# A change to a kernel

A Trainium2 kernel in raw Bass. Each change is traced through the code before it is run; then its result is given, and at the end why.

## The inputs

From the reference program:

~~~python
kernel_name = 'mk_decoder_postln_d1_seqx_r4_7e9924'
~~~

The reference program's inputs, by name, type and shape:

~~~text
x: float32 [4, 1024, 256]
ctx_1024: float32 [4, 77, 256]
L0_attn_w_q: float32 [256, 256]
L0_attn_w_k: float32 [256, 256]
L0_attn_w_v: float32 [256, 256]
L0_attn_w_o: float32 [256, 256]
L0_xattn_Wq: float32 [256, 256]
L0_xattn_bq: float32 [256]
L0_xattn_Wk: float32 [256, 256]
L0_xattn_bk: float32 [256]
L0_xattn_Wv: float32 [256, 256]
L0_xattn_bv: float32 [256]
L0_ffn_gate_w: float32 [256, 8]
L0_ffn_gate_b: float32 [8]
L0_ffn_w1: float32 [8, 256, 1024]
L0_ffn_b1: float32 [8, 1024]
L0_ffn_w2: float32 [8, 1024, 256]
L0_ffn_b2: float32 [8, 256]
~~~

## The kernel

This version passes the check below. Parts that the changes do not touch are left out, as marked.

~~~python
from contextlib import ExitStack
import numpy as np
import concourse.bass as bass
from concourse import mybir
F32, BF16 = mybir.dt.float32, mybir.dt.bfloat16
I32, U32 = mybir.dt.int32, mybir.dt.uint32
ALU, ACT, AX = mybir.AluOpType, mybir.ActivationFunctionType, mybir.AxisListType
P = 128
B, S, D = 4, 1024, 256
C = 77
CP = 96
H, HD = 16, 16
NE, F = 8, 1024
KD = D // P
TB = S // P
NT = B * TB
FT = F // P
NH = B * H
EPS = 1e-5
BETA = D ** -0.5
Q_PARTS = "hhhmml"
K_PARTS = "hmlhmh"
STACK = 16 * len(Q_PARTS)
FULL = STACK + 3
ROWS_E = B * S + P
FFN_TILES = 2 * NT + NE - 1
SPARE = FFN_TILES - 2 * NT
# ... lines 28 to 33 stand in the diff
    def __init__(self, sem, per=0, by=1, credit=0):
        self.sem, self.per, self.by, self.credit = sem, per, by, credit
    def value(self, it, k):
        return it * (self.per * self.by) + (k + self.credit) * self.by
    def wait(self, eng, it, k):
        v = self.value(it, k)
        if isinstance(v, int) and v <= 0:
            return
        eng.wait_ge(self.sem, v)
def settle(eng, sem):
    eng.sem_inc(sem, 1)
def build_program(nc, x, xT, wqT, wkT, wvT, woT, ctxT, cWqT, cbq, cWk, cbk, cWv, cbv,
# ... lines 46 to 49 left out
    g.cbv, g.gate_w, g.gate_b, g.w1, g.b1T, g.w2 = cbv, gate_w, gate_b, w1, b1T, w2
    g.b2, g.eye, g.lower, g.steps, g.out = b2, eye, lower, steps, out
    g.q_dram = nc.dram_tensor("q_stacks", [NH, STACK, S], BF16).ap()
# ... lines 53 to 58 stand in the diff
        g.ident = sb("ident", [P, P])
        g.ident_b = sb("ident_b", [P, P], BF16)
# ... lines 61 to 67 left out
        g.woT_sb = sb("woT_sb", [P, KD, D])
        g.b1_sb = sb("b1T_sb", [P, NE * FT])
        g.fold = sb("fold", [P, KD, B * C])
        g.fold_b = sb("fold_b", [1, B * C])
        g.cv = sb("cv", [CP, B, D])
# ... lines 73 to 81 stand in the diff
        g.made = sem("constants_made")
        g.settled = sem("settled").sem
        g.col = {}
        at = 0
# ... lines 86 to 89 left out
        with nc.sbuf_tensor("v_all", [P, NH, TB, HD], F32) as g.v_all:
# ... lines 91 to 95 left out
def project(nc, g):
    with ExitStack() as st:
        def sb(n, s, d=F32): return st.enter_context(nc.sbuf_tensor(n, s, d))
        def ps(n, s, d=F32): return st.enter_context(nc.psum_tensor(n, s, d))
        def sem(n, **kw): return Ticks(st.enter_context(nc.semaphore(n)), **kw)
        CH = 512
        NC = S // CH
        U = 2
        w_qk = sb("w_qk", [P, 2, KD, D])
        w_v = sb("w_v", [P, KD, D])
# ... lines 106 to 118 stand in the diff
        qk_in = sem("qk_in", by=16)
        v_in = sem("v_in", by=16)
        cross_in = sem("cross_in", by=16)
        x_in = [sem(f"x_in{u}", per=1, by=16 * KD) for u in range(U)]
        NQ = 4 * NC
        NV = TB // 2
        qk_done = sem("qk_done", per=U * NQ, credit=U * NQ)
        v_done = sem("v_done", per=U * NV, credit=U * NV)
        h_done = sem("h_done", per=U * NQ, credit=U * NQ)
# ... lines 128 to 137 left out
        with nc.Block() as block:
# ... lines 139 to 254 left out
            def _(pe):
# ... lines 256 to 259 left out
                with pe.Fori(0, B // U) as it:
                    for u in range(U):
# ... lines 262 to 269 left out
                        for n in range(u * NV, (u + 1) * NV):
                            v_out.wait(pe, it, n - 1)
                            for t in range(2):
                                tok = (2 * (n % NV) + t) * P
                                for k in range(KD):
                                    mm = pe.matmul(pv[n % 2][:, t * D:(t + 1) * D], xs[:, u, k, tok:tok + P],
# ... lines 276 to 278 left out
                for m in range(KD):
                    for k in range(KD):
                        mm = pe.matmul(pc[m][:, 0:B * C], c_w[:, 0, k, m * P:(m + 1) * P], c_x[:, k, :],
                                       start=k == 0, stop=k == KD - 1)
                    mm.then_inc(cross_mm.sem, 1)
                for m in range(KD):
                    cross_k.wait(pe, 0, KD)
                    for k in range(KD):
                        mm = pe.matmul(pc[m][:, 0:B * C], c_w[:, 1, k, m * P:(m + 1) * P], c_k[:, k, :],
# ... lines 288 to 290 left out
                for k in range(KD):
                    mm = pe.matmul(pv[0][0:1, 0:B * C], c_bq[:, k:k + 1], c_k[:, k, :],
                                   start=k == 0, stop=k == KD - 1)
                mm.then_inc(cross_mm.sem, 1)
                rest_done.wait(pe, B // U - 1, U * NQ)
                g.made.wait(pe, 0, 4)
                for b in range(B):
                    for k in range(KD):
                        pe.matmul(pq[b][0:C, 0:D], c_x[:, k, b * C:(b + 1) * C], c_w[:, 2, k, :],
# ... lines 300 to 546 stand in the diff
        def sb(n, s, d=F32): return st.enter_context(nc.sbuf_tensor(n, s, d))
        def ps(n, s, d=F32): return st.enter_context(nc.psum_tensor(n, s, d))
        def sem(n): return st.enter_context(nc.semaphore(n))
# ... lines 550 to 560 stand in the diff
        mv_a, mv_b = (sb(f"mv_{ph}", [P, TB, 2]) for ph in "AB")
        dev_a, dev_b = (sb(f"dev_{ph}", [P, TB]) for ph in "AB")
        rstd_a, rstd_b = (sb(f"rstd_{ph}", [P, TB]) for ph in "AB")
# ... lines 564 to 577 left out
        pos = sb("pos", [P, TB, NE])
        picked = sb("picked", [P, TB, NE])
# ... lines 580 to 593 stand in the diff
        max_done, rec_done, mixed, stat_2_done, aggr_2_done, norm_2_done = (
            sem("nr_max"), sem("rec"), sem("mixed"), sem("stat_2"), sem("aggr_2"), sem("norm_2"))
# ... lines 596 to 606 left out
        set_up, pads_ready, pads_at, pads_in, spare_in = (
            sem(n) for n in ("nr_set_up", "pads_ready", "pads_at", "pads_in", "spare_in"))
        def tile_at(b, t):
            return b * TB + t if 0 <= b < B and 0 <= t < TB else None
        with nc.Block() as block:
            @block.sync
# ... lines 613 to 618 stand in the diff
                            sp.wait_ge(added, TB * it)
                        settle(sp, payload_left)
                        sp.dma_start(x_sb, g.x.rearrange("(b t p) d -> p b t d", p=P, t=TB)[:, it]).then_inc(x_in, 16)
                    for h, late in ((1, 2), (0, 1)):
                        b = it - late
                        if 0 <= b < B:
                            sp.wait_ge(norm_2_done, b * TB + h * G + G)
                            sp.dma_start(g.x2_dram[0:B * S, :].rearrange("(b h t p) d -> p (b h) t d", p=P, t=G, h=2)[:, b * 2 + h],
                                         x2[:, h * G:h * G + G, :]).then_inc(x2_out[h], 16)
# ... lines 628 to 638 left out
                for e in range(NE):
                    row = sp.value_load(pad_i[0:1, e:e + 1], min_val=0, max_val=X_ROWS - P)
                    sp.dma_start(g.xe_dram[bass.ds(row, P), :], pad_rows[:, e, :]).then_inc(pads_in, 16)
                sp.wait_ge(pads_in, 16 * NE)
                for h in range(2):
                    sp.wait_ge(x2_out[h], 16 * B)
# ... lines 645 to 663 stand in the diff
                    if j:
                        pe.wait_ge(b_copied, j)
                    for k in range(KD):
                        mm = pe.transpose(pT_b[:, k, :], x1[:, j % TB, k * P:(k + 1) * P], g.ident[:, :])
                    mm.then_inc(b_turned, 1)
                def score(j):
                    pe.wait_ge(b_copied, j + 1)
                    if j:
                        pe.wait_ge(soft_done, j)
                    own = slice(j // TB * C, j // TB * C + C)
# ... lines 674 to 701 left out
                def ranks(b):
                    pe.wait_ge(route, routed(b, "both"))
                    flat = both[:, :, :].rearrange("p t e -> p (t e)")
# ... lines 705 to 713 left out
                for it in range(B + 2):
                    for tick in range(2 * TB):
# ... lines 716 to 723 left out
                        if (j := tile_at(it - 1, tick - 3)) is not None:
                            cross(j)
                        if (j := tile_at(it - 1, tick - 2)) is not None:
# ... lines 727 to 734 stand in the diff
                            keep_warm(2, TB * min(it, B))
                        if tick == 10 and 0 <= it - 2 < B:
# ... lines 737 to 753 stand in the diff
                        act.wait_ge(scored, j)
                    act.copy(turned_b[:, :, :], pT_b[:, :, :]).then_inc(b_copied, 1)
                def copy_2(j):
# ... lines 757 to 759 left out
                    act.copy(turned_c[:, :, :], pT_c[:, :, :]).then_inc(c_copied, 1)
# ... lines 761 to 767 left out
                def copy_p(j):
                    act.wait_ge(p_turned, j + 1)
                    if j:
                        act.wait_ge(crossed, j)
                    act.copy(prT[:, :], pPT[:, :]).then_inc(p_copied, 1)
# ... lines 773 to 778 stand in the diff
                    act.copy(pay[1][:, t, 0:D], x2[:, t]).then_inc(filled, 1)
                def gap_exp(b):
                    act.wait_ge(route, routed(b, "gap"))
                    act.activation(gap_e[:, :], gap[:, :], ACT.Exp).then_inc(gap_exped, 1)
                for it in range(B + 1):
                    for tick in range(2 * TB):
# ... lines 785 to 788 left out
                        if (j := tile_at(it - 1, tick - 1)) is not None:
                            soft(j)
                        if (j := tile_at(it - 2, tick - 2)) is not None:
# ... lines 792 to 801 stand in the diff
                    copy_2((B - 1) * TB + t)
                for t in range(TB):
# ... lines 804 to 806 left out
            def _(dve):
                def add(j):
                    b, t = divmod(j, TB)
                    dve.wait_ge(projected, j + 1)
# ... lines 811 to 908 left out
                def rows_and_weights(b):
# ... lines 910 to 925 left out
                    dve.reciprocal(first, gap[:, :]).then_inc(route, 1)
                    dve.wait_ge(route, routed(b, "w_first"))
                    dve.tensor_tensor(second, gap_e[:, :], first, ALU.mult).then_inc(route, 1)
# ... lines 929 to 931 left out
                    dve.tensor_copy(pos_i[:, :, :], pos_f[:, :, :]).then_inc(route, 1)
                dve.memset(eps[:, :], EPS).then_inc(set_up, 1)
# ... lines 934 to 942 stand in the diff
                            rec(j)
                        if (j := tile_at(it - 1, tick - 1)) is not None:
                            max_(j)
                        if (j := tile_at(it, tick - 4)) is not None:
# ... lines 947 to 971 left out
                        if 0 <= it - 2 < B:
# ... lines 973 to 978 left out
                            if tick == 11:
                                rows_and_weights(it - 2)
                dve.wait_ge(route, routed(B - 1, "pos_i"))
                tile_table(nc, dve, g, st, pad_i, x1, pads_at)
# ... lines 983 to 988 stand in the diff
                        if 0 <= (b := it - 1) < B:
                            pool.wait_ge(aggr_2_done, b * TB + h * G + G)
                            pool.tensor_tensor(dev_b[:, own], mv_b[:, own, 1], eps[:, 0:G], ALU.add).then_inc(var_2_done, 1)
# ... lines 992 to 1011 left out
def tile_table(nc, dve, g, st, pad_i, room, pads_at):
    def sb(n, s, d=F32): return st.enter_context(nc.sbuf_tensor(n, s, d))
    tabled = st.enter_context(nc.semaphore("tabled"))
    T = FFN_TILES
# ... lines 1016 to 1021 left out
    before = sb("before", [P, T])
    row = sb("row", [P, T])
# ... lines 1024 to 1051 left out
def experts(nc, g):
    U = 8
    IT = -(-FFN_TILES // U)
    XS = 4
    GT = 4
    NG = NT // GT
    with ExitStack() as st:
        def sb(n, s, d=F32): return st.enter_context(nc.sbuf_tensor(n, s, d))
        def ps(n, s, d=F32): return st.enter_context(nc.psum_tensor(n, s, d))
        def sem(n, **kw): return Ticks(st.enter_context(nc.semaphore(n)), **kw)
        b2_sb = sb("b2_sb", [P, NE, D])
# ... lines 1063 to 1069 stand in the diff
        y = [sb(f"y{i}", [P, D]) for i in range(2)]
        pX = [ps(f"pX{i}", [P, KD, P]) for i in range(2)]
        pH = [ps(f"pH{i}", [P, FT, P]) for i in range(2)]
        pY = [ps(f"pY{i}", [P, D]) for i in range(2)]
# ... lines 1074 to 1092 left out
        def over(eng, body):
            body(0)
            with eng.Fori(1, IT - 1) as it:
                body(it)
            body(IT - 1)
# ... lines 1098 to 1102 left out
        def rows(dram, n):
            return dram[n * GT * P:(n + 1) * GT * P, :].rearrange("(p t) d -> p t d", t=GT)
# ... lines 1105 to 1109 left out
                def load(it, tile):
                    row = number(sp, it, tile, 0)
                    if exists(it, tile - XS):
                        kept.wait(sp, it, tile - XS + 1)
                        settle(sp, settled_sp.sem)
                        turned.wait(sp, it, tile - XS + 1)
                        settle(sp, settled_sp.sem)
                    sp.dma_start(xg[tile % XS][:, :], g.xe_dram[bass.ds(row, P), :]).then_inc(x_in[tile % XS].sem, 16)
                for t in range(3):
                    load(0, t)
                def body(it):
                    for u in range(U):
                        if exists(it, u + 3):
                            load(it, u + 3)
# ... lines 1124 to 1159 left out
                def body(it):
                    for u in range(U):
                        if exists(it, u + 1):
                            up(it, u + 1)
                        if exists(it, u + 2):
                            turn_x(it, u + 2)
                        if exists(it, u):
                            down(it, u)
# ... lines 1168 to 1185 left out
                def body(it):
                    for u in range(U):
                        if exists(it, u + 2):
                            copy_x(it, u + 2)
                        if exists(it, u + 1):
                            relu(it, u + 1)
# ... lines 1192 to 1229 left out
                def body(it):
                    for u in range(U):
                        if exists(it, u + 2):
                            copy_w1(it, u + 2)
                            keep(it, u + 2)
                        if exists(it, u):
                            result(it, u)
# ... lines 1237 to 1263 left out
                def body(it):
                    for u in range(U):
                        if exists(it, u):
                            scatter(it, u)
# ... lines 1268 to 1311 left out
~~~

## The check

Each version is built for the chip and then run in the instruction-level simulator with its race detector on. The run must end, and the outputs must be finite and agree with the reference within bounds. A version can fail by a data race, a semaphore race, a deadlock, NaN or inf, wrong values, a read of memory that it has not written, or a refusal by the build. The simulator fills memory that was never written with NaN and refuses most reads of bytes that still belong to an earlier tile.

## Change 1, to the kernel above

~~~diff
--- before.py
+++ after.py
@@ -28,6 +28,8 @@
 X_ROWS = NE * ROWS_E + SPARE * P
 PAYLOAD = 260
 Y_ROWS = B * S + (NE + SPARE) * P
+PER = H // KD
+QC = S // 4
 class Shared:
     pass
 class Ticks:
@@ -53,6 +55,7 @@
     g.k_dram = nc.dram_tensor("k_stacks", [NH, STACK, S], BF16).ap()
     g.xe_dram = nc.dram_tensor("x_by_expert", [X_ROWS, PAYLOAD], F32).ap()
     g.x2_dram = nc.dram_tensor("x2", [Y_ROWS, D], F32).ap()
+    g.r_dram = nc.dram_tensor("reciprocals", [NH // PER, 4 * PER, QC], F32).ap()
     with ExitStack() as st:
         def sb(n, s, d=F32): return st.enter_context(nc.sbuf_tensor(n, s, d))
         def sem(n, **kw): return Ticks(st.enter_context(nc.semaphore(n)), **kw)
@@ -73,9 +76,13 @@
         g.neg_half = sb("neg_half", [P, TB])
         g.w1_sb = sb("w1_sb", [P, NE, KD, F])
         g.table = sb("table", [P, 2, FFN_TILES], I32)
-        g.attn = sb("attn", [P, NH, TB, HD])
-        g.x2_tiles = g.attn[:, :, :, :].rearrange("p h t d -> p (h t d)").rearrange("p (t d) -> p t d", d=D)
-        g.x2_in = sem("x2_in", by=16)
+        g.attn_t = sb("attn_t", [P, B, KD, S])
+        g.o_sums = [None, sb("o_sums1", [4 * PER, QC])]
+        g.o_recs = sb("o_recs", [4 * PER, QC])
+        g.flat = g.attn_t[:, :, :, :].rearrange("p b k s -> p (b k s)")
+        g.x2_tiles = g.flat.rearrange("p (t d) -> p t d", d=D)
+        g.o_back, g.sums_back, g.recs_stored, g.reps_in, g.rec_made, g.scaled, g.settled_dma = (
+            sem(n).sem for n in ("o_back", "sums_back", "recs_stored", "reps_in", "rec_made", "scaled", "settled_dma"))
         g.w1_in = sem("w1_in", by=16)
         g.w2_in = sem("w2_in", by=16)
         g.const_in = sem("const_in", by=16)
@@ -106,13 +113,14 @@
         xs = sb("xs", [P, U, KD, S])
         part = sb("part", [P, 4, 3, S], BF16)
         rest = sb("rest", [P, 4, CH])
-        c_x = sb("c_x", [P, KD, B * C])
-        c_w = sb("c_w", [P, 3, KD, D])
+        w1_room = g.w1_sb[:, :, :, :].rearrange("p e k f -> p (e k f)")
+        c_x = w1_room[:, 0:KD * B * C].rearrange("p (k n) -> p k n", k=KD)
+        c_w = w1_room[:, 1024:1024 + 3 * KD * D].rearrange("p (i k d) -> p i k d", i=3, k=KD)
         c_bk = sb("c_bk", [P, KD])
         c_bq = sb("c_bq", [P, KD])
         c_bv = sb("c_bv", [1, D])
-        c_k = sb("c_k", [P, KD, B * C])
-        zeros = g.attn[:, 0:D // (TB * HD)].rearrange("p h t d -> p (h t d)")
+        c_k = w1_room[:, 3072:3072 + KD * B * C].rearrange("p (k n) -> p k n", k=KD)
+        zeros = g.flat[:, 0:D]
         pq = [ps(f"pq{i}", [P, CH]) for i in range(4)]
         pv = [ps(f"pv{i}", [P, CH]) for i in range(2)]
         pc = [ps(f"pc{i}", [P, CH]) for i in range(2)]
@@ -300,247 +308,260 @@
                                   start=k == 0, stop=False)
                     pe.matmul(pq[b][0:C, 0:D], g.ones[0:1, 0:C], c_bv[:, :],
                               start=False, stop=True).then_inc(cross_mm.sem, 1)
+def reciprocals(dve, g, n, quarter):
+    if quarter == 0:
+        dve.wait_ge(g.sums_back, 16 * PER * (n + 1))
+        if n:
+            dve.wait_ge(g.recs_stored, 16 * n)
+    own = slice(quarter * QC // 4, (quarter + 1) * QC // 4)
+    dve.reciprocal(g.o_recs[:, own], g.o_sums[n % 2][:, own]).then_inc(g.rec_made, 1)
+def spread_recs(sp, g, n):
+    sp.wait_ge(g.rec_made, 4 * (n + 1))
+    sp.dma_start(g.r_dram[n], g.o_recs[:, :]).then_inc(g.recs_stored, 16)
+def load_reps(sp, g, n):
+    sp.wait_ge(g.recs_stored, 16 * (n + 1))
+    if n:
+        sp.wait_ge(g.scaled, n)
+        settle(sp, g.settled_dma)
+    for h in range(PER):
+        row = g.r_dram[n, 4 * h:4 * h + 4].rearrange("(o j) q -> o (j q)", o=1)
+        sp.dma_start(g.o_rep[HD * h:HD * (h + 1), :], row.to_broadcast([HD, S])).then_inc(g.reps_in, 16)
+def scale_heads(pool, g, n):
+    b, k = divmod(n, KD)
+    pool.wait_ge(g.o_back, 16 * PER * (n + 1))
+    pool.wait_ge(g.reps_in, 16 * PER * (n + 1))
+    pool.tensor_tensor(g.attn_t[:, b, k, :], g.attn_t[:, b, k, :], g.o_rep[:, :], ALU.mult).then_inc(g.scaled, 1)
 def attend(nc, g):
-    LEAD = 15
-    U = 4
-    UN = U * TB
-    IT = NH // U
+    PAIRS = NH * TB // 2
+    HP = TB // 2
+    LEAD = 2 * HP
+    RING = 4
     HALF = S // 2
     SCALE = float(HD) ** -0.5
     VW = 32
-    W1_PIECES = NE * KD // IT
-    g.w1_loads = IT
+    W1_PIECES = 1
+    g.w1_loads = NE * KD // W1_PIECES
     with ExitStack() as st:
         def sb(n, s, d=F32): return st.enter_context(nc.sbuf_tensor(n, s, d))
         def ps(n, s, d=F32): return st.enter_context(nc.psum_tensor(n, s, d))
-        def sem(n, **kw): return Ticks(st.enter_context(nc.semaphore(n)), **kw)
-        qs = [sb(f"qs{i}", [FULL, S], BF16) for i in range(U)]
-        ks = [sb(f"ks{i}", [FULL, S], BF16) for i in range(U)]
+        def sem(n): return st.enter_context(nc.semaphore(n))
+        o_dram = nc.dram_tensor("attention_out", [NH, P, QC], F32).ap()
+        m_dram = nc.dram_tensor("minus_maxima", [NH, 32, P], BF16).ap()
+        qs = [sb(f"qs{i}", [FULL, S], BF16) for i in range(RING)]
+        ks = [sb(f"ks{i}", [FULL, S], BF16) for i in range(RING)]
         vs = [sb(f"vs{i}", [P, TB, VW]) for i in range(2)]
         ex = [sb(f"ex{i}", [P, S]) for i in range(4)]
-        o_sb = [sb(f"o_sb{i}", [P, D]) for i in range(2)]
-        mx = [sb(f"mx{i}", [P, TB]) for i in range(2)]
-        neg = sb("neg", [P, TB])
+        o_sb = [sb(f"o_sb{i}", [P, QC]) for i in range(2)]
+        g.o_sums[0] = sb("o_sums0", [4 * PER, QC])
+        g.o_rep = sb("o_rep", [P, S])
+        neg = [sb(f"neg{i}", [P, TB]) for i in range(2)]
         left = sb("left", [P, TB])
-        minus = sb("minus", [P, TB])
-        neg_parts = [sb(f"neg_parts{i}", [P, 3, TB], BF16) for i in range(2)]
-        neg_rows = [sb(f"neg_rows{i}", [3 * TB, P], BF16) for i in range(2)]
-        rec = [sb(f"rec{i}", [P, TB]) for i in range(2)]
+        neg_parts = [sb(f"neg_parts{i}", [P, 32], BF16) for i in range(2)]
+        neg_turned = [sb(f"neg_turned{i}", [P, 32], BF16) for i in range(2)]
         pa = [ps(f"pa{i}", [P, S]) for i in range(2)]
         pb = [ps(f"pb{i}", [P, HALF]) for i in range(2)]
-        po = [ps(f"po{i}", [P, HALF]) for i in range(2)]
-        loaded = [sem(f"loaded{i}", per=1, by=32) for i in range(U)]
-        rows_in = [sem(f"rows_in{i}", per=1, by=16) for i in range(U)]
-        a_done = sem("a_done", per=UN)
-        max_done = sem("max_done", per=UN)
-        POOL_OPS = 6
-        pool_step = sem("pool_step", per=POOL_OPS * U)
-        parts_t = sem("parts_t", per=U)
-        parts_out = sem("parts_out", per=U)
-        b_done = sem("b_done", per=2 * UN)
-        e_done = sem("e_done", per=2 * UN)
-        pv_done = sem("pv_done", per=UN)
-        o_out = sem("o_out", per=U)
-        o_t = sem("o_t", per=U)
-        rec_done = sem("rec_done", per=U)
-        norm_done = sem("norm_done", per=U)
+        po = ps("po", [P, QC])
+        loaded = [sem(f"loaded{i}") for i in range(RING)]
+        parts_stored = [sem(f"parts_stored{i}") for i in range(2)]
+        rows_in = [sem(f"rows_in{i}") for i in range(RING)]
+        o_stored = [sem(f"o_stored{i}") for i in range(2)]
+        a_done, max_done, b_done, e_done, pv_done = (sem(n) for n in ("a_done", "max_done", "b_done", "e_done", "pv_done"))
+        v_ready, neg_split, parts_t, o_out = sem("v_ready"), sem("neg_split"), sem("parts_t"), sem("o_out")
         set_up = sem("set_up")
-        def over(eng, body):
-            body(0)
-            with eng.Fori(1, IT - 1) as it:
-                body(it)
-            body(IT - 1)
-        def there(it, i):
-            return not isinstance(it, int) or 0 <= it * U + i < NH
+        settled_dma = g.settled_dma
         with nc.Block() as block:
             @block.sync
             def _(sp):
-                def load(it, i):
-                    b_done.wait(sp, it, 2 * TB * (i - U + 1))
-                    head = it * U + i
-                    sp.dma_start(qs[i % U][0:STACK, :], g.q_dram[bass.ds(head, 1)].rearrange("h r t -> (h r) t")
-                                 ).then_inc(loaded[i % U].sem, 16)
-                    sp.dma_start(ks[i % U][0:STACK, :], g.k_dram[bass.ds(head, 1)].rearrange("h r t -> (h r) t")
-                                 ).then_inc(loaded[i % U].sem, 16)
-                def rows(it, i):
-                    parts_out.wait(sp, it, i + 1)
-                    sp.dma_start(qs[i % U][STACK:FULL, :], neg_rows[i % 2][:, :]).then_inc(rows_in[i % U].sem, 16)
+                def load(i):
+                    if i >= RING:
+                        sp.wait_ge(b_done, 2 * TB * (i - RING + 1))
+                        settle(sp, settled_dma)
+                    sp.dma_start(qs[i % RING][0:STACK, :], g.q_dram[i]).then_inc(loaded[i % RING], 16)
+                    sp.dma_start(ks[i % RING][0:STACK, :], g.k_dram[i]).then_inc(loaded[i % RING], 16)
+                def store_parts(i):
+                    sp.wait_ge(parts_t, i + 1)
+                    sp.dma_start(m_dram[i].rearrange("c (q r) -> q c r", q=4),
+                                 neg_turned[i % 2][:, :]).then_inc(parts_stored[i % 2], 16)
+                def load_rows(i):
+                    sp.wait_ge(parts_stored[i % 2], 16 * (i // 2 + 1))
+                    sp.dma_start(qs[i % RING][STACK:FULL, :], m_dram[i, 0:3 * TB].rearrange("(a t) p -> a (t p)", a=3)
+                                 ).then_inc(rows_in[i % RING], 16)
+                def store_out(i):
+                    sp.wait_ge(o_out, i + 1)
+                    sp.dma_start(o_dram[i], o_sb[i % 2][:, :]).then_inc(o_stored[i % 2], 16)
+                def load_out(i):
+                    b, h = divmod(i, H)
+                    k, h = divmod(h, PER)
+                    sp.wait_ge(o_stored[i % 2], 16 * (i // 2 + 1))
+                    n = i // PER
+                    if h == 0 and n >= 2:
+                        sp.wait_ge(g.rec_made, 4 * (n - 1))
+                        settle(sp, settled_dma)
+                    by_dim = o_dram[i].rearrange("(j c) q -> c j q", j=4)
+                    sp.dma_start(g.attn_t[HD * h:HD * (h + 1), b, k, :].rearrange("c (j q) -> c j q", j=4), by_dim[0:HD]
+                                 ).then_inc(g.o_back, 16)
+                    sp.dma_start(g.o_sums[n % 2][4 * h:4 * h + 4, :], by_dim[HD]).then_inc(g.sums_back, 16)
                 for i in range(3):
-                    load(0, i)
-                rows(0, 0)
-                def body(it):
-                    for i in range(U):
-                        if there(it, i + 3):
-                            load(it, i + 3)
-                        if there(it, i + 1):
-                            rows(it, i + 1)
-                    sp.dma_start(g.w1_sb[:, :, :, :].rearrange("p e k f -> p (e k) f")[:, bass.ds(it * W1_PIECES, W1_PIECES)],
-                                 g.w1.rearrange("e (k p) f -> p (e k) f", p=P)[:, bass.ds(it * W1_PIECES, W1_PIECES)]
-                                 ).then_inc(g.w1_in.sem, 16)
-                over(sp, body)
+                    load(i)
+                store_parts(0)
+                load_rows(0)
+                for i in range(NH):
+                    if i + 3 < NH:
+                        load(i + 3)
+                    if i + 1 < NH:
+                        store_parts(i + 1)
+                    if i:
+                        store_out(i - 1)
+                    if i + 1 < NH:
+                        load_rows(i + 1)
+                    if i:
+                        load_out(i - 1)
+                    n, s = divmod(i, PER)
+                    if n and s == 2:
+                        spread_recs(sp, g, n - 1)
+                    if n and s == 3:
+                        load_reps(sp, g, n - 1)
+                    if PER <= i < PER + g.w1_loads:
+                        w = i - PER
+                        sp.dma_start(g.w1_sb[:, w // KD, w % KD, :], g.w1[w // KD, w % KD * P:(w % KD + 1) * P, :]
+                                     ).then_inc(g.w1_in.sem, 16)
+                store_out(NH - 1)
+                load_out(NH - 1)
             @block.gpsimd
             def _(pool):
                 one = g.ones[:, :]
-                set_up.wait(pool, 0, U + 3)
+                pool.wait_ge(set_up, RING + 4)
                 g.made.wait(pool, 0, 4)
-                def values(it, i):
-                    pv_done.wait(pool, it, TB * (i - 1))
-                    pool_step.wait(pool, it, POOL_OPS * i)
-                    pool.tensor_tensor(vs[i % 2][:, :, 0:HD],
-                                       g.v_all[:, bass.ds(it * U + i, 1)].rearrange("p h t d -> p (h t) d"),
-                                       one.rearrange("p (t d) -> p t d", t=TB), ALU.mult).then_inc(pool_step.sem, 1)
-                def split(it, i):
-                    max_done.wait(pool, it, TB * (i + 1))
-                    parts_t.wait(pool, it, i - 1)
-                    dst, src = neg_parts[i % 2], mx[i % 2][:, :]
-                    pool_step.wait(pool, it, POOL_OPS * i + 1)
-                    pool.tensor_tensor(neg[:, :], src, minus[:, :], ALU.mult).then_inc(pool_step.sem, 1)
-                    pool_step.wait(pool, it, POOL_OPS * i + 2)
-                    pool.tensor_tensor(dst[:, 0, :], neg[:, :], one[:, 0:TB], ALU.mult).then_inc(pool_step.sem, 1)
-                    pool_step.wait(pool, it, POOL_OPS * i + 3)
-                    pool.tensor_tensor(left[:, :], neg[:, :], dst[:, 0, :], ALU.subtract).then_inc(pool_step.sem, 1)
-                    pool_step.wait(pool, it, POOL_OPS * i + 4)
-                    pool.tensor_tensor(dst[:, 1, :], left[:, :], one[:, 0:TB], ALU.mult).then_inc(pool_step.sem, 1)
-                    pool_step.wait(pool, it, POOL_OPS * i + 5)
-                    pool.tensor_tensor(dst[:, 2, :], left[:, :], dst[:, 1, :], ALU.subtract).then_inc(pool_step.sem, 1)
-                values(0, 0)
-                split(0, 0)
-                def body(it):
-                    for i in range(U):
-                        if there(it, i + 1):
-                            values(it, i + 1)
-                            split(it, i + 1)
-                over(pool, body)
+                def values(i):
+                    if i >= 2:
+                        pool.wait_ge(pv_done, HP * (i - 1))
+                    pool.tensor_tensor(vs[i % 2][:, :, 0:HD], g.v_all[:, i], one.rearrange("p (t d) -> p t d", t=TB),
+                                       ALU.mult).then_inc(v_ready, 1)
+                def split(i):
+                    pool.wait_ge(max_done, TB * (i + 1))
+                    if i >= 2:
+                        pool.wait_ge(parts_t, i - 1)
+                    part = [neg_parts[i % 2][:, TB * a:TB * (a + 1)] for a in range(3)]
+                    src = neg[i % 2][:, :]
+                    pool.tensor_tensor(part[0], src, one[:, 0:TB], ALU.mult).then_inc(neg_split, 1)
+                    pool.wait_ge(neg_split, 4 * i + 1)
+                    pool.tensor_tensor(left[:, :], src, part[0], ALU.subtract).then_inc(neg_split, 1)
+                    pool.wait_ge(neg_split, 4 * i + 2)
+                    pool.tensor_tensor(part[1], left[:, :], one[:, 0:TB], ALU.mult).then_inc(neg_split, 1)
+                    pool.wait_ge(neg_split, 4 * i + 3)
+                    pool.tensor_tensor(part[2], left[:, :], part[1], ALU.subtract).then_inc(neg_split, 1)
+                values(0)
+                split(0)
+                for i in range(NH):
+                    if i + 1 < NH:
+                        split(i + 1)
+                        values(i + 1)
+                    n, s = divmod(i, PER)
+                    if n and s == 4:
+                        scale_heads(pool, g, n - 1)
             @block.tensor
             def _(pe):
-                def score_max(it, n):
+                def score_max(n):
                     i, t = divmod(n, TB)
                     if t == 0:
-                        loaded[i % U].wait(pe, it, i // U + 1)
-                    max_done.wait(pe, it, n - 1)
+                        pe.wait_ge(loaded[i % RING], 32 * (i // RING + 1))
+                    if n >= 2:
+                        pe.wait_ge(max_done, n - 1)
                     for half in range(2):
                         mm = pe.matmul(pa[n % 2][:, half * HALF:(half + 1) * HALF],
-                                       qs[i % U][0:STACK, t * P:(t + 1) * P],
-                                       ks[i % U][0:STACK, half * HALF:(half + 1) * HALF], start=True, stop=True)
-                    mm.then_inc(a_done.sem, 1)
-                def score_exp(it, n):
+                                       qs[i % RING][0:STACK, t * P:(t + 1) * P],
+                                       ks[i % RING][0:STACK, half * HALF:(half + 1) * HALF], start=True, stop=True)
+                    mm.then_inc(a_done, 1)
+                def score_exp(n):
                     i, t = divmod(n, TB)
                     if t == 0:
-                        rows_in[i % U].wait(pe, it, i // U + 1)
+                        pe.wait_ge(rows_in[i % RING], 16 * (i // RING + 1))
                     for half in range(2):
-                        e_done.wait(pe, it, 2 * n - 1 + half)
-                        pe.matmul(pb[half][:, :], ks[i % U][:, t * P:(t + 1) * P],
-                                  qs[i % U][:, half * HALF:(half + 1) * HALF], start=True, stop=True
-                                  ).then_inc(b_done.sem, 1)
-                def values(it, n):
-                    i, t = divmod(n, TB)
-                    if t == 0:
-                        pool_step.wait(pe, it, POOL_OPS * i + 1)
-                        norm_done.wait(pe, it, i - 1)
-                        parts_out.wait(pe, it, i + 1)
-                    e_done.wait(pe, it, 2 * n + 2)
-                    for j in range(4):
-                        mm = pe.matmul(po[i % 2][32 * j:32 * j + VW, 0:D], vs[i % 2][:, t, :],
-                                       ex[n % 4][:, j * D:(j + 1) * D], start=t == 0, stop=t == TB - 1,
-                                       tile_position=(0, 32 * j))
-                    mm.then_inc(pv_done.sem, 1)
-                def turn_output(it, i):
-                    o_out.wait(pe, it, i + 1)
-                    for t in range(2):
-                        mm = pe.transpose(po[i % 2][:, D + t * P:D + (t + 1) * P], o_sb[i % 2][:, t * P:(t + 1) * P],
-                                          g.ident[:, :])
-                    mm.then_inc(o_t.sem, 1)
-                def turn_parts(it, i):
-                    pool_step.wait(pe, it, POOL_OPS * (i + 1))
-                    norm_done.wait(pe, it, i - 1)
-                    pe.transpose(po[i % 2][0:3 * TB, 0:P // 2].bitcast(BF16),
-                                 neg_parts[i % 2][:, :, :].rearrange("p a t -> p (a t)"), g.ident_b[:, :]
-                                 ).then_inc(parts_t.sem, 1)
-                g.const_in.wait(pe, 0, 7)
-                g.made.wait(pe, 0, 4)
-                set_up.wait(pe, 0, U + 2)
-                for n in range(TB):
-                    score_max(0, n)
-                turn_parts(0, 0)
-                for n in range(TB, LEAD):
-                    score_max(0, n)
-                score_exp(0, 0)
-                def body(it):
-                    for n in range(UN):
-                        i, t = divmod(n, TB)
-                        if t == 2 and there(it, i - 1):
-                            turn_output(it, i - 1)
-                        if t == 5 and there(it, i + 1):
-                            turn_parts(it, i + 1)
-                        if there(it, (n + 1) // TB):
-                            score_exp(it, n + 1)
-                        values(it, n)
-                        if there(it, (n + LEAD) // TB):
-                            score_max(it, n + LEAD)
-                over(pe, body)
-                turn_output(IT, -1)
+                        if n:
+                            pe.wait_ge(e_done, 2 * n - 1 + half)
+                        pe.matmul(pb[half][:, :], ks[i % RING][:, t * P:(t + 1) * P],
+                                  qs[i % RING][:, half * HALF:(half + 1) * HALF], start=True, stop=True
+                                  ).then_inc(b_done, 1)
+                def sums(p):
+                    i, s = divmod(p, HP)
+                    if s == 0:
+                        pe.wait_ge(v_ready, i + 1)
+                        if i:
+                            pe.wait_ge(o_out, i)
+                    pe.wait_ge(e_done, 4 * p + 4)
+                    for n in (2 * p, 2 * p + 1):
+                        t = n % TB
+                        for j in range(4):
+                            mm = pe.matmul(po[32 * j:32 * j + VW, :], vs[i % 2][:, t, :],
+                                           ex[n % 4][:, j * QC:(j + 1) * QC], start=t == 0, stop=t == TB - 1,
+                                           tile_position=(0, 32 * j))
+                    mm.then_inc(pv_done, 1)
+                pe.wait_ge(set_up, RING + 4)
+                for n in range(2 * LEAD):
+                    score_max(n)
+                for p in range(PAIRS):
+                    score_exp(2 * p)
+                    if p:
+                        sums(p - 1)
+                    score_exp(2 * p + 1)
+                    if p + LEAD < PAIRS:
+                        score_max(2 * (p + LEAD))
+                        score_max(2 * (p + LEAD) + 1)
+                sums(PAIRS - 1)
             @block.scalar
             def _(act):
-                def exponentials(it, n):
+                def exponentials(n):
                     for half in range(2):
-                        b_done.wait(act, it, 2 * n + 1 + half)
-                        if half == 0:
-                            pv_done.wait(act, it, n - 3)
+                        act.wait_ge(b_done, 2 * n + 1 + half)
+                        if half == 0 and n >= 4:
+                            act.wait_ge(pv_done, (n - 4) // 2 + 1)
                         act.activation(ex[n % 4][:, half * HALF:(half + 1) * HALF], pb[half][:, :], ACT.Exp,
-                                       scale=SCALE).then_inc(e_done.sem, 1)
-                def take_output(it, i):
-                    pv_done.wait(act, it, TB * (i + 1))
-                    o_t.wait(act, it, i - 1)
-                    act.copy(o_sb[i % 2][:, :], po[i % 2][:, 0:D]).then_inc(o_out.sem, 1)
-                def take_parts(it, i):
-                    parts_t.wait(act, it, i + 1)
-                    rows_in[(i - 2) % U].wait(act, it, (i - 2) // U + 1)
-                    act.copy(neg_rows[i % 2][:, :], po[i % 2][0:3 * TB, 0:P // 2].bitcast(BF16)).then_inc(parts_out.sem, 1)
-                take_parts(0, 0)
-                def body(it):
-                    for n in range(UN):
-                        i, t = divmod(n, TB)
-                        exponentials(it, n)
-                        if t == 0 and there(it, i - 1):
-                            take_output(it, i - 1)
-                        if t == 5 and there(it, i + 1):
-                            take_parts(it, i + 1)
-                over(act, body)
-                take_output(IT, -1)
+                                       scale=SCALE).then_inc(e_done, 1)
+                def take_output(i):
+                    act.wait_ge(pv_done, HP * (i + 1))
+                    if i >= 2:
+                        act.wait_ge(o_stored[i % 2], 16 * (i // 2))
+                    act.copy(o_sb[i % 2][:, :], po[:, :]).then_inc(o_out, 1)
+                for p in range(PAIRS):
+                    exponentials(2 * p)
+                    if p and p % HP == 0:
+                        take_output(p // HP - 1)
+                    exponentials(2 * p + 1)
+                take_output(NH - 1)
             @block.vector
             def _(dve):
-                def maxima(it, n):
+                def maxima(n):
                     i, t = divmod(n, TB)
-                    if t == 0:
-                        pool_step.wait(dve, it, POOL_OPS * (i - 1))
-                    a_done.wait(dve, it, n + 1)
-                    dve.tensor_reduce(mx[i % 2][:, t:t + 1], pa[n % 2][:, :], AX.X, ALU.max).then_inc(max_done.sem, 1)
-                def normalise(it, i):
-                    o_t.wait(dve, it, i + 1)
-                    tile = po[i % 2][:, D:2 * D].rearrange("p (t j d) -> p t j d", t=2, j=4)
-                    r = rec[i % 2][:, :].rearrange("p (j t) -> p t j", j=4)
-                    dve.reciprocal(r, tile[:, :, :, HD]).then_inc(rec_done.sem, 1)
-                    rec_done.wait(dve, it, i + 1)
-                    dst = g.attn[:, bass.ds(it * U + i, 1)].rearrange("p h (j t) d -> p t (h j) d", j=4)
-                    dve.tensor_tensor(dst, tile[:, :, :, 0:HD],
-                                      r.rearrange("p t (j o) -> p t j o", o=1).to_broadcast([P, 2, 4, HD]),
-                                      ALU.mult).then_inc(norm_done.sem, 1)
-                for i in range(U):
-                    dve.memset(ks[i][STACK:FULL, :], 1.0).then_inc(set_up.sem, 1)
+                    if t == 0 and i >= 2:
+                        dve.wait_ge(neg_split, 4 * (i - 1))
+                    dve.wait_ge(a_done, n + 1)
+                    dve.tensor_reduce(neg[i % 2][:, t:t + 1], pa[n % 2][:, :], AX.X, ALU.max, negate=True
+                                      ).then_inc(max_done, 1)
+                def turn_parts(i):
+                    dve.wait_ge(neg_split, 4 * (i + 1))
+                    if i >= 2:
+                        dve.wait_ge(parts_stored[i % 2], 16 * (i // 2))
+                    dve.transpose(neg_turned[i % 2][:, :], neg_parts[i % 2][:, :]).then_inc(parts_t, 1)
+                for i in range(RING):
+                    dve.memset(ks[i][STACK:FULL, :], 1.0).then_inc(set_up, 1)
                 for i in range(2):
-                    dve.memset(vs[i][:, :, HD:VW], 1.0).then_inc(set_up.sem, 1)
-                dve.memset(minus[:, :], -1.0).then_inc(set_up.sem, 1)
-                for n in range(LEAD):
-                    maxima(0, n)
-                def body(it):
-                    for n in range(UN):
-                        i, t = divmod(n, TB)
-                        if there(it, (n + LEAD) // TB):
-                            maxima(it, n + LEAD)
-                        if t == 2 and there(it, i - 1):
-                            normalise(it, i - 1)
-                over(dve, body)
-                normalise(IT, -1)
+                    dve.memset(vs[i][:, :, HD:VW], 1.0).then_inc(set_up, 1)
+                for i in range(2):
+                    dve.memset(neg_parts[i][:, :], 0.0).then_inc(set_up, 1)
+                for n in range(2 * LEAD):
+                    maxima(n)
+                    if n == TB + 2:
+                        turn_parts(0)
+                for p in range(PAIRS):
+                    if p + LEAD < PAIRS:
+                        maxima(2 * (p + LEAD))
+                        maxima(2 * (p + LEAD) + 1)
+                    i, s = divmod(p, HP)
+                    if s == 0 and i + 1 < NH:
+                        turn_parts(i + 1)
+                    n, s = divmod(p, HP * PER)
+                    if n and HP + 2 <= s < HP + 6:
+                        reciprocals(dve, g, n - 1, s - HP - 2)
 def norm_route(nc, g):
     G = TB // 2
     with ExitStack() as st:
@@ -550,11 +571,11 @@
         x1 = sb("x1", [P, TB, D])
         x_sb = g.w2_sb[:, NE - 1]
         x2 = sb("x2_sb", [P, TB, D])
-        room = g.attn[:, :, :, :].rearrange("p h t d -> p (h t d)")
+        g.o_rep = x2[:, 0:S // D].rearrange("p t d -> p (t d)")
+        room = g.flat
         pad_rows = room[:, TB * PAYLOAD:(TB + NE + SPARE) * PAYLOAD].rearrange("p (e w) -> p e w", w=PAYLOAD)
         pay = [room[:, 0:TB * PAYLOAD].rearrange("p (t w) -> p t w", w=PAYLOAD), sb("pay1", [P, TB, PAYLOAD])]
-        at = sb("at", [P, D])
-        turned_a, turned_b, turned_c = (sb(f"turned_{ph}", [P, KD, P]) for ph in "ABC")
+        turned_b, turned_c = (sb(f"turned_{ph}", [P, KD, P]) for ph in "BC")
         pr = sb("pr", [P, CP])
         prT = sb("prT", [CP, P])
         stats_a, stats_b = (sb(f"stats_{ph}", [P, TB, 6]) for ph in "AB")
@@ -580,14 +601,14 @@
         pos_f = sb("pos_f", [P, 2, TB])
         pos_i = sb("pos_i", [P, 2, TB], I32)
         pad_i = sb("pad_i", [P, NE], I32)
-        pT_a, pT_b, pT_c = (ps(f"pT_{ph}", [P, KD, P]) for ph in "ABC")
+        pT_b, pT_c = (ps(f"pT_{ph}", [P, KD, P]) for ph in "BC")
         pO_a, pO_b = (ps(f"pO_{ph}", [P, D]) for ph in "AB")
         pS = ps("pS", [P, 512])
         pPT = ps("pPT", [CP, P])
         pG = ps("pG", [P, 3, TB, NE])
-        gathered, a_copied, b_copied, c_copied = sem("gathered"), sem("a_copied"), sem("b_copied"), sem("c_copied")
+        b_copied, c_copied = sem("b_copied"), sem("c_copied")
         soft_done, p_copied, filled, gap_exped = sem("soft_done"), sem("p_copied"), sem("filled"), sem("gap_exped")
-        a_turned, projected, b_turned, scored = sem("a_turned"), sem("projected"), sem("b_turned"), sem("scored")
+        projected, b_turned, scored = sem("projected"), sem("b_turned"), sem("scored")
         p_turned, crossed, c_turned, gated, counted = (
             sem("p_turned"), sem("crossed"), sem("c_turned"), sem("gated"), sem("counted"))
         added, stat_1_done, aggr_1_done, norm_1_done = sem("added"), sem("stat_1"), sem("aggr_1"), sem("norm_1")
@@ -613,6 +634,8 @@
             def _(sp):
                 def load_w2(e):
                     sp.dma_start(g.w2_sb[:, e], g.w2[e].rearrange("(f p) d -> p f d", p=P)).then_inc(g.w2_in.sem, 16)
+                spread_recs(sp, g, NH // PER - 1)
+                load_reps(sp, g, NH // PER - 1)
                 for it in range(B + 2):
                     if it < B:
                         if it:
@@ -645,19 +668,14 @@
                 sp.wait_ge(spare_in, 16)
             @block.tensor
             def _(pe):
-                def turn_a(j):
-                    pe.wait_ge(gathered, j + 1)
-                    if j:
-                        pe.wait_ge(a_copied, j)
-                    for k in range(KD):
-                        mm = pe.transpose(pT_a[:, k, :], at[:, k * P:(k + 1) * P], g.ident[:, :])
-                    mm.then_inc(a_turned, 1)
                 def proj(j):
-                    pe.wait_ge(a_copied, j + 1)
+                    b, t = divmod(j, TB)
+                    pe.wait_ge(g.scaled, KD * (b + 1))
                     if j:
                         pe.wait_ge(added, j)
                     for k in range(KD):
-                        mm = pe.matmul(pO_a[:, :], turned_a[:, k, :], g.woT_sb[:, k, :], start=k == 0, stop=k == KD - 1)
+                        mm = pe.matmul(pO_a[:, :], g.attn_t[:, b, k, t * P:(t + 1) * P], g.woT_sb[:, k, :],
+                                       start=k == 0, stop=k == KD - 1)
                     mm.then_inc(projected, 1)
                 def turn_1(j):
                     pe.wait_ge(norm_1_done, j + 1)
@@ -727,8 +745,6 @@
                             turn_p(j)
                         if (j := tile_at(it, tick - 3)) is not None:
                             proj(j)
-                        if (j := tile_at(it, tick - 2)) is not None:
-                            turn_a(j)
                         if tick == 0:
                             keep_warm(6, TB * min(it - 1, B))
                         if tick == 8:
@@ -737,17 +753,6 @@
                             ranks(it - 2)
             @block.scalar
             def _(act):
-                def gather(j):
-                    b, t = divmod(j, TB)
-                    if j:
-                        act.wait_ge(a_turned, j)
-                    act.copy(at[:, :].rearrange("p (h d) -> p h d", h=H), g.attn[:, b * H:(b + 1) * H, t, :]
-                             ).then_inc(gathered, 1)
-                def copy_a(j):
-                    act.wait_ge(a_turned, j + 1)
-                    if j:
-                        act.wait_ge(projected, j)
-                    act.copy(turned_a[:, :, :], pT_a[:, :, :]).then_inc(a_copied, 1)
                 def copy_1(j):
                     act.wait_ge(b_turned, j + 1)
                     if j:
@@ -773,6 +778,8 @@
                 def fill(j):
                     b, t = divmod(j, TB)
                     act.wait_ge(norm_2_done, j + 1)
+                    if j == 0:
+                        act.wait_ge(projected, TB + 1)
                     if b:
                         act.wait_ge(scattered[t], 32 * b)
                     act.copy(pay[0][:, t, 0:D], x2[:, t])
@@ -792,10 +799,6 @@
                             fill(j)
                         if (j := tile_at(it - 1, tick - 2)) is not None:
                             copy_p(j)
-                        if (j := tile_at(it, tick - 2)) is not None:
-                            copy_a(j)
-                        if (j := tile_at(it, tick - 1)) is not None:
-                            gather(j)
                         if tick == 11 and it >= 2:
                             gap_exp(it - 2)
                 for t in range(TB):
@@ -934,9 +937,11 @@
                 dve.memset(pay[1][:, :, D:PAYLOAD], 0.0).then_inc(set_up, 1)
                 dve.memset(pr[:, C:CP], 0.0).then_inc(set_up, 1)
                 dve.wait_ge(set_up, 3)
+                for quarter in range(4):
+                    reciprocals(dve, g, NH // PER - 1, quarter)
                 for it in range(B + 2):
                     if it == B:
-                        dve.wait_ge(gathered, B * TB)
+                        dve.wait_ge(projected, B * TB)
                         dve.tensor_copy(pad_rows[:, :, D].bitcast(I32), g.step_c[:, g.col["pads"]]).then_inc(pads_ready, 1)
                     for tick in range(2 * TB):
                         if (j := tile_at(it - 1, tick - 2)) is not None:
@@ -983,6 +988,7 @@
             @block.gpsimd
             def _(pool):
                 pool.wait_ge(set_up, 2)
+                scale_heads(pool, g, NH // PER - 1)
                 for it in range(B + 2):
                     for h in range(2):
                         own = slice(h * G, h * G + G)
@@ -1063,7 +1069,7 @@
         xg = [sb(f"xg{i}", [P, PAYLOAD]) for i in range(XS)]
         y_tag = [sb(f"y_tag{i}", [P, 2], I32) for i in range(XS)]
         xgT = [sb(f"xgT{i}", [P, KD, P]) for i in range(2)]
-        w1_e = [g.attn[:, (2 + i) * H:(3 + i) * H].rearrange("p h t d -> p (h t d)").rearrange("p (k f) -> p k f", k=KD)
+        w1_e = [g.flat[:, (2 + i) * KD * F:(3 + i) * KD * F].rearrange("p (k f) -> p k f", k=KD)
                 for i in range(2)]
         hT = [sb(f"hT{i}", [P, FT, P]) for i in range(2)]
         y_raw = sb("y_raw", [P, D])
~~~

### Trace

1. The hunks in order.
- Constants `PER = 8` and `QC = 256`; DRAM `r_dram` [8, 32, 256].
- `attn` becomes `attn_t` [P, 4, 2, 1024]. New are `o_sums[1]`, `o_recs`, `flat` and seven semaphores, among them `o_back`, `sums_back`, `recs_stored`, `reps_in`, `rec_made`, `scaled`.
- `project`: `c_x`, `c_w`, `c_k` move into `w1_sb`, and `zeros` into `flat`.
- Helpers `reciprocals`, `spread_recs`, `load_reps`, `scale_heads`.
- `attend` is unrolled: rings `qs`/`ks` of 4, one `po`, maxima through a DVE transpose and `m_dram`, output through `o_dram`.
- `norm_route`: `gather`, `turn_a`, `copy_a` go. `proj` reads `attn_t`, `o_rep` aliases `x2`, `fill(0)` waits on `projected`, and the last chunk 7 is scaled here.
- `experts`: `w1_e` views `flat`.

2. Aliases in `project`. `w1_room` has 8*2*1024 = 16384 floats. `c_x` takes 0..615, `c_w` 1024..2559, `c_k` 3072..3687, all disjoint. The first w1 load is at head 8 of the next block, behind heads already computed. `flat` has 8192 floats, as `attn` had. This closes.

3. Minus maxima. `neg_parts` is [128, 32]: 24 columns from the splits, 8 from `memset(..., 0.0)`. `pool.wait_ge(set_up, RING + 4)` needs 8; the increments are 4+2+2 = 8. The 32x32 block transpose gives row 32q+c, column r, and `"c (q r) -> q c r"` walks it in that order. Both sides hold 4096 elements. `m_dram[i, 0:24]` as (a t) p gives three rows of 1024, for partitions 96..98. The layout is right. `neg_turned[i % 2]` is rewritten after `parts_stored[i % 2] >= 16*(i//2)`, which for i=2 is head 0's store. Store i+2 is issued only after `load_rows(i)` waited, so each wait has one candidate DMA.

4. Pool chain. `left` is rewritten by head i+1 after `neg_split >= 4(i+1)+1`, past the previous fourth split. `neg[i % 2]` is reused after `4*(i-1)`, head i-2's four operations. This closes.

5. Do PE, ACT and DVE lock up? At p=4 (head 1), PE issues `score_exp(8)`, then `sums(3)`, which waits for `e_done` 16, met by tile 7. ACT then takes output 0 at `pv_done` 4, and `sums(4)` waits for `o_out` 1. DVE at p=4 does maxima 24 and 25, then `turn_parts(2)`; head 3 was loaded at sp i=0. At p=38, DVE needs tiles up to 93, head 11; `load(11)` is at sp i=8. For `spread_recs(0)` at sp i=10, `rec_made` 4 comes at DVE p=41, needing tile 99 of head 12, loaded at sp i=9. `score_exp(83)` is head 10, whose rows come at sp i=9. `scale_heads(0)` follows `values(13)` on Pool and needs reps from sp i=11, whose `store_parts(12)` uses `split(12)`, already issued. No cycle. The last trip p=255 issues no further maxima, and `sums(255)` follows.

6. PSUM. `pa` takes 4 banks, `pb` 2, `po` 1. The four column tiles of `po` lie in different quadrants, so each `start` clears only its own, as the Trainium skill's PSUM page describes. ACT reads `po` after `pv_done`; PE restarts it after `o_out`. This closes.

7. Output layout. Row 32j+c of `o_dram[i]` becomes c, j, q. `by_dim[0:16]` fills partitions 16h..16h+15, and `by_dim[16]`, the ones column, fills `o_sums` rows 4h..4h+3. `r_dram[n, 4h:4h+4]` flattens to 1024 reciprocals broadcast to 16 partitions. Values match the D order k*128+16h+d.

8. Ownership of `sums_back`. sp issues `g.o_sums[n % 2][4 * h:4 * h + 4, :]` with `.then_inc(g.sums_back, 16)` for each head. DVE does `dve.wait_ge(g.sums_back, 16 * PER * (n + 1))`, 128 for n=0. Can another DMA fill that count? At sp i=8 `load_out(7)` is issued; at i=9 `load_out(8)`. The latter waits for `o_stored[0] >= 80`, head 8's store, and its guard `if h == 0 and n >= 2` is false at n=1. sp does not wait for `load_out(7)`'s count on `sums_back`.

9. Is head 8's load perhaps ordered behind the DVE wait? DVE reaches it at p=38. Head 8's output is taken at ACT p=36, since `take_output(8)` runs at p = 4*9 = 36. Its store and load depend on `o_out` and `o_stored`, never on `rec_made` 1. So heads 0..6 give 112, and the last 16 may come from head 7, head 8, or a mixture. Head 8's 16 could then stand in for head 7's at DVE's wait. The Trainium skill's DMA page says that completion is not FIFO per issuing engine, and warns that two DMAs in flight sharing one semaphore can satisfy a wait for the earlier one.

10. For n=1 the same holds: `load_out(16)` waits for `o_stored[0] >= 144`, its own store, and for `rec_made >= 4`, from n=0, while DVE waits for 256. `o_back` has the same form: `pool.wait_ge(g.o_back, 16 * PER * (n + 1))` at Pool i=12 with heads 8 and on already loading, but its loads of 16 partitions run on all 16 engines, and head 8's is issued only after head 8's store, queued behind head 7's load on those engines, has landed. The waits for n=7 ask for 1024, the total, and are sound.

11. Contrast with `reps_in`: `load_reps(n)` first waits for `scaled >= n`, which follows the full previous count, so only one batch is open. `recs_stored` has one DMA open at a time. Both close.

12. `norm_route`. `o_rep` lies in `x2`. `scale_heads(7)` precedes every Pool `rstd_a` operation, and `rstd_1_done` comes from a later Pool instruction, whose completion on all cores follows each core's share; the normalising lines are left out. `pay[0]` covers floats 0..2079, which is b=0 plus 32 tokens of b=1, tile 8; the `projected >= 9` in `fill(0)` covers it. `pad_rows` waits for 32 tiles. `o_sums[1]` and `o_recs` persist for n=7.

13. Removed waits. PE in `attend` loses `const_in` 7 and `made` 4. `project` still prints `g.made.wait(pe, 0, 4)`; whether that also covers `woT_sb` and `ident` lies in left-out lines. SBUF growth is a few KiB, and the total cannot be formed.

14. Weighing: layouts, rings and progress hold. The fault met first is the partial count on `sums_back` at DVE p=38. It exists by dependency, but a detector or simulator that keeps one queue's DMAs in order would not report it. The forecast is a semaphore race.

Verdict before the run: it fails with a semaphore race (chance of passing: 45 in 100).

### Result

The version failed with a semaphore race.

~~~text
SemaphoreRace: DVE (I-11773) waits for semaphore $101 sums_back >= 128, which can be met by SP (I-1005) (incremented it to 16), SP (I-1018) (incremented it to 32), SP (I-1031) (incremented it to 48), SP (I-1044) (incremented it to 64), SP (I-1057) (incremented it to 80), SP (I-1070) (incremented it to 96), SP (I-1083) (incremented it to 112), SP (I-1096) (incremented it to 128) and also by SP (I-1018) (incremented it to 32), SP (I-1031) (incremented it to 48), SP (I-1044) (incremented it to 64), SP (I-1057) (incremented it to 80), SP (I-1070) (incremented it to 96), SP (I-1083) (incremented it to 112), SP (I-1096) (incremented it to 128), SP (I-1110) (incremented it to 144): on hardware the wait may pass after either.
~~~

## Trying a fix

Steps 8 to 10 found this fault. The message's DVE wait `sums_back >= 128` counts heads 0 to 7, SP I-1005 to I-1096; I-1110 is head 8, able to replace I-1005. `o_back` has a wait of the same form. SP can collect both counts before opening the next chunk.

~~~diff
--- before.py
+++ after.py
@@ -395,4 +395,8 @@
                     sp.wait_ge(o_stored[i % 2], 16 * (i // 2 + 1))
                     n = i // PER
+                    if h == 0 and n:
+                        sp.wait_ge(g.o_back, 16 * PER * n)
+                        sp.wait_ge(g.sums_back, 16 * PER * n)
+                        settle(sp, settled_dma)
                     if h == 0 and n >= 2:
                         sp.wait_ge(g.rec_made, 4 * (n - 1))
~~~

Head 8n's increments now come after every increment that the DVE and Pool waits for chunk n-1 count, so neither wait has a substitute. SP waits only for loads it has already issued, which adds no cycle. The other printed counters appear to have one open batch each. What may still surface is a hidden fault in `norm_route`, likely around constants whose `const_in` wait left `attend`, or aliases touched in left-out lines; a pass is the likelier outcome. Chance of passing: 76 in 100.

The patched version passed the check.

The pass confirms that the two waits before a chunk's first head clear the race on `sums_back`; the `o_back` wait had no run of its own. The patch cures the fault, though the patched version was not run on a chip. It holds SP's later transfers behind those two waits.

## Why change 1 failed

The deciding rule: an increment that a wait did not count, and that could stand in for one that it did count, is safe only when it is ordered after that wait, or after the increments that the wait counted. The Trainium skill's DMA page adds that completion is not FIFO per issuing engine, and that DMAs in flight on one semaphore can fill each other's count.

Before the change these lines had no such count: DVE normalised straight from PSUM after `o_t.wait(dve, it, i + 1)`, whose increments all came from PE.

The trace in hindsight. The verdict was right. Steps 8 and 9 decided it: eight heads make up the count, and nothing holds head 8's load behind DVE's wait. Step 9 is too narrow, since it takes heads 0 to 6 as counted; the message leaves out head 0's increment instead. The result settles step 14's doubt: the checker does not take these `sums_back` loads as completing in order merely because they share one queue. Step 10's wait on `o_back` is not named by this message; the patched version makes SP wait for that count as well. Its pass also bears out the outcome of steps 12 and 13, which rested partly on left-out lines.

To carry over. When a change counts batches of DMAs on one cumulative semaphore, check, for each consumer's wait on the current batch, that every increment of the next batch is ordered, by whatever chain of waits, after that wait or after all the increments that it counts.
